# A change to a kernel

A Trainium2 kernel in raw Bass. Each change is traced through the code before it is run; then its result is given, and at the end why.

## The inputs

From the reference program:

~~~python
kernel_name = 'mk_seq_postln_d2_jaxref_r8_8be355'
~~~

The reference program's inputs, by name, type and shape:

~~~text
L0_attn_x: float32 [16, 256, 128]
L0_attn_Wqkv: float32 [128, 384]
L0_attn_Wo: float32 [128, 128]
L0_attn_bo: float32 [128]
L0_ffn_router_weight: float32 [128, 8]
L0_ffn_gate_up_proj: float32 [8, 128, 256]
L0_ffn_gate_up_proj_bias: float32 [8, 256]
L0_ffn_down_proj: float32 [8, 128, 128]
L0_ffn_down_proj_bias: float32 [8, 128]
L1_attn_Wq: float32 [256, 128]
L1_attn_Wk: float32 [256, 128]
L1_attn_Wv: float32 [128, 128]
L1_attn_Wo: float32 [128, 128]
L1_ffn_gate_w: float32 [8, 128]
L1_ffn_ln_gamma: float32 [128]
L1_ffn_ln_beta: float32 [128]
L1_ffn_fc1s: float32 [8, 512, 128]
L1_ffn_b1s: float32 [8, 512]
L1_ffn_fc2s: float32 [8, 128, 512]
L1_ffn_b2s: float32 [8, 128]
~~~

## The kernel

This version passes the check below. Parts that the changes do not touch are left out, as marked.

~~~python
from contextlib import ExitStack
import concourse.bass as bass
from concourse import mybir
F32 = mybir.dt.float32
BF16 = mybir.dt.bfloat16
ALU = mybir.AluOpType
ACT = mybir.ActivationFunctionType
I32 = mybir.dt.int32
U16 = mybir.dt.uint16
AX_X = mybir.AxisListType.X
P = 128
NB, T, C = 16, 256, 128
NTOK = NB * T
NTILE = NTOK // P
H, HD = 16, 8
HV = HD + 1
VW = 32
F1 = 4 * C
W1 = 2 * F1 + 4 + C
CH = 512
NCH = NTOK // CH
FD = 16
E = 8
ALPHA, LIMIT = 1.702, 7.0
CAP = NTOK // E
ROUNDS = 13
SLOTA, SLOTB = 16, 32
YBUFS = 3
UNIT = 512
HALF = NTILE // 2
NUNIT = (2 * P * HALF + E * (UNIT - 1)) // UNIT
WX = 2 * P + 4
# ... lines 33 to 38 stand in the diff
DEN_EPS = 1e-12
NPART = 3
BUFS1, AHEAD1 = 4, 2
NLOAD1 = 6
PART_ORDER = ((0, 1, 2), (2, 1, 0))
SLOT_RUNS = {"q": ((0, 0, 3), (3, 0, 2), (5, 0, 1)), "k": ((0, 0, 3), (3, 1, 2), (5, 2, 1))}
MID_HI_LO = (1, 0, 2)
NSTORE = 4
RUNS0 = {"q": ((0, 0, 4), (4, 0, 2)), "k": ((0, 0, 2), (2, 0, 4))}
UH = 8
NU = NB * H // UH
EPS = 1e-5
RSQRT_SEED = 0x5F3759DF
BIG = 1e30
QROWS = 7
SROWS = 6 * HD + QROWS + 3
BUFS = 8
LEAD = 3
NLOAD0 = 8
XBUFS = 4
AHEAD = 2
def after(eng, sem, n):
    if isinstance(n, int) and n <= 0:
        return
    eng.wait_ge(sem, n)
class Semaphores:
    def __init__(self, nc):
        self.nc, self.taken = nc, []
    def __enter__(self):
        return self
    def release(self):
        self.nc.clear_and_free_semaphores(self.taken)
    def take(self, name):
        self.taken.append(self.nc.alloc_semaphore(name))
        return self.taken[-1]
    def __exit__(self, *exc):
        if exc[0] is None:
            self.nc.clear_and_free_semaphores(self.taken)
            self.nc.all_engine_barrier()
def settled(eng, sem, n, gate):
    after(eng, sem, n)
    if not isinstance(n, int):
        eng.sem_inc(gate, 1)
def layer0_attention(nc, io, xn, norm, consts):
    scratch = [nc.dram_tensor(f"scratch0_{n}", [NCH, NSTORE, P, CH], BF16, kind="Internal").ap() for n in "qk"]
    with ExitStack() as keep:
        v_all = keep.enter_context(nc.sbuf_tensor("v_all0", [P, NTILE, H, HV], F32))
        wo = keep.enter_context(nc.sbuf_tensor("wo0", [P, P], F32))
        bo = keep.enter_context(nc.sbuf_tensor("bo0", [P, 1, C], F32))
        stacks = [keep.enter_context(nc.sbuf_tensor(f"{n}st0", [P, BUFS, 4, T], BF16)) for n in "qk"]
        project_layer0(nc, io, scratch, stacks, v_all, wo, bo, xn, consts)
        attend_softmax(nc, io, stacks, scratch, v_all, xn, norm, consts, wo, bo)
def load_stacks(sp, b, stacks, scratch, done, names="qk"):
    s, t0 = 2 * b % BUFS, T * (b % 2)
    for name in names:
        st, sc = stacks["qk".index(name)], scratch["qk".index(name)]
        src = sc[b // 2, :, :, :].rearrange("s (d h) t -> (s d) h t", h=H)
        for m in range(2):
            for s0, part, n in RUNS0[name]:
                r0 = 64 * m + HD * s0
                sp.dma_start(st[r0:r0 + HD * n, s:s + 2, :, :].rearrange("p s i t -> p (s i) t"),
                             src[HD * part:HD * (part + n), m:H:2, t0:t0 + T]).then_inc(done, 16)
def project_layer0(nc, io, scratch, stacks, v_all, wo, bo, xn, consts):
    with ExitStack() as ctx:
        def sb(name, shape, dt=F32):
            return ctx.enter_context(nc.sbuf_tensor(name, shape, dt))
        def ps(name, shape, dt=F32):
            return ctx.enter_context(nc.psum_tensor(name, shape, dt))
        phase = consts["semaphores"]
        def sem(name):
            return phase.take(name)
        ident, ident_bf = consts["ident"], consts["ident_bf"]
        tri4, upper, ones_sq = consts["tri4"], consts["upper"], consts["ones_sq"]
        xc = sb("xc", [P, XBUFS, CH])
        crow = sb("crow", [P, 2, T], BF16)
        wqk = sb("wqk", [P, 4, P])
        wv = sb("wv", [P, P])
        rot = sb("rot", [P, 2, 1, T])
        tri_f = sb("tri_f", [P, P])
# ... lines 118 to 284 left out
                nc.gpsimd.tensor_copy(stack_rows[1][:, 3 * BUFS:4 * BUFS, :], crow[:, 1:2, :].to_broadcast([P, BUFS, T])).then_inc(s_rows2, 1)
                for u in range(2):
                    chunk(0, u)
                with pool.Fori(1, NCH // 2 - 1) as k:
                    for u in range(2):
                        chunk(k, u)
                chunk(NCH // 2 - 1, 0)
def picked_experts(nc, stacks, scratch, v_all, xn, stats, norm, consts):
    ident, upper, ones_sq = consts["ident"], consts["upper"], consts["ones_sq"]
    picked, done_d = consts["picked"], consts["downs"]
    with ExitStack() as ctx:
        def sb(name, shape, dt=F32):
            return ctx.enter_context(nc.sbuf_tensor(f"m0_{name}", shape, dt))
        def ps(name, shape, dt=F32):
            return ctx.enter_context(nc.psum_tensor(f"m0_{name}", shape, dt))
        phase = consts["picks"]
        def sem(name):
            return phase.take(f"m0_{name}")
        wr, wall, wd, bd, sel, desc, reset, units_of, sizes, third = [consts["later"][n] for n in (
            "wr", "wall", "wd0", "bd0", "sel", "desc", "reset", "units_of", "sizes", "third")]
        wqk, wv = consts["later"]["wqk1"], consts["later"]["wv1"]
        bdr = sb("bdr", [P, C])
        bdp = sb("bdp", [P, 3, C], BF16)
        bdq = sb("bdq", [P, 4, C], BF16)
        minus = sb("minus", [P, P], BF16)
        shift = sb("shift", [P, NTILE])
        lg = sb("lg", [P, 2, HALF, E])
        mask = sb("mask", [P, 2, 2 * HALF, E])
        ra = [sb(f"route{i}", [P, HALF, E]) for i in range(2)]
        rs = [sb(f"pick{i}", [P, HALF, 1]) for i in range(4)]
        gap = sb("gap", [P, 2, HALF, 1])
        total = sb("total", [P, HALF, 1])
        wk = sb("wk", [P, 2, NTILE])
        both = sb("both", [P, 2, HALF, E])
        tot, upto, begin = [sb(n, [P, E, HALF]) for n in ("tot", "upto", "begin")]
        full, nun, uend, ustart = sb("full", [P, E, 4]), sb("nun", [P, E, 1]), sb("uend", [P, E]), sb("ustart", [P, E, 1])
        where = sb("where", [P, 1, HALF, E])
        found = sb("found", [P, 2, HALF, E])
        place = sb("place", [P, 2, HALF, 1])
        idx = sb("idx", [P, 2, NTILE], I32)
        past = sb("past", [P, NUNIT, E])
        owner = sb("owner", [P, NUNIT, 1])
        expert = sb("expert", [P, 2 * NUNIT], I32)
        ones8 = sb("ones8", [P, E])
        xin = sb("xin", [P, XIN, CH])
        xT = sb("xT", [P, 2, CH])
        wbuf = sb("wbuf", [P, WBUFS, WX])
        gatec, upc, glu, act = [sb(n, [P, 2, CH]) for n in ("gatec", "upc", "glu", "act")]
        empty = sb("empty", [P, CH])
        ob = sb("ob", [P, OBUFS, CH])
        got = sb("got", [P, GBUFS, 2, CH])
        bns = sb("bns", [P, NTILE, 6])
        ve2, t2, rstd2, shift2 = [sb(n, [P, NTILE]) for n in ("ve2", "t2", "rstd2", "shift2")]
        x2T = sb("x2T", [P, 2, CH])
        parts = sb("parts", [P, 8, 3, CH], BF16)
        ps_x = [ps(f"ps_x{i}", [P, CH]) for i in range(2)]
        ps_g = [ps(f"ps_g{i}", [P, CH]) for i in range(2)]
        ps_u = [ps(f"ps_u{i}", [P, CH]) for i in range(2)]
        ps_d = [ps(f"ps_d{i}", [P, CH]) for i in range(2)]
        ps_qk, ps_v = ps_g + ps_u, ps_d[0]
        s_x1 = sem("tile_normalised")
        s_x1a = sem("tile_normalised_by_act")
        s_x1p = sem("tile_normalised_by_pool")
        s_sh = sem("shift_ready")
        s_inv = sem("spread_inverted")
        s_xp = sem("x_transposed")
        s_xT = sem("x_rows_copied")
        s_lg = sem("logits_ready")
        s_lk = sem("logits_kept")
        s_rt = sem("routing_step")
        s_ro = sem("runner_up_compared")
        s_ra = sem("routing_exp_done")
        s_sel = sem("picks_marked")
        s_pre = sem("picks_counted")
        s_idx = sem("places_found")
        s_eu = sem("unit_experts_found")
        s_bnd = sem("bounds_ready")
        s_bd = sem("down_bias_split")
        s_min = sem("minus_identity_ready")
        s_empty = sem("zeros_ready")
        s_clear = [sem(f"picked_rows_cleared{i}") for i in range(2)]
        s_sc = [sem(f"picks_scattered{i}") for i in range(2)]
        s_xin = [sem(f"unit_loaded{i}") for i in range(XIN)]
        s_up = sem("unit_transposed")
        s_ux = sem("unit_rows_copied")
        s_wb = sem("unit_weights_copied")
        s_g = sem("gate_ready")
        s_u = sem("up_ready")
        s_gc = sem("gate_clipped")
        s_uc = sem("up_clipped")
        s_gl = sem("glu_done")
        s_act = sem("activation_ready")
        s_dn = sem("unit_reduced")
        s_ob = sem("unit_copied")
        s_ost = [sem(f"unit_stored{i}") for i in range(OBUFS)]
        s_got = [sem(f"picks_gathered{i}") for i in range(GBUFS)]
        s_y = sem("pick_added")
        s_bn = sem("row_stats_taken")
        s_ag = sem("row_stats_merged")
        s_iv = sem("spread2_inverted")
        s_sh2 = sem("shift2_ready")
        s_x2 = sem("tile2_normalised")
        s_x2a = sem("tile2_normalised_by_act")
        s_x2p = sem("x2_transposed")
        s_x2T = sem("x2_rows_copied")
        s_q = sem("qk_projected")
        s_hi = sem("hi_done")
        s_r1 = sem("hi_subtracted")
        s_mid = sem("mid_done")
        s_r2 = sem("mid_subtracted")
        s_lo = sem("lo_done")
        s_vp = sem("v_projected")
        s_vc = sem("v_copied")
        s_ones = sem("ones_set")
        s_store = [sem(f"parts_stored{i}") for i in range(8)]
        s_first = sem("first_stacks_loaded")
        NU2 = 2 * NUNIT
        def part(c, i, level):
            return parts[:, 4 * (c % 2) + i, PART_ORDER[i // 2][level], :]
        def unit_rows(store, n):
            u = n % NUNIT
            return store[n // NUNIT][UNIT * u:UNIT * u + UNIT, :].rearrange("(p j) c -> p (j c)", j=4)
        def inversions(c):
            return (1, 1, 2, 2, 3, 4, 5, 6)[c]
        consts["layer0"].release()
        with nc.Block() as block:
            @block.sync
            def _(sp):
                def clear(n):
                    sp.dma_start(unit_rows(picked, n), empty[:, :]).then_inc(s_clear[n // NUNIT], 16)
                def load(n):
                    if n % NUNIT == 0:
                        sp.wait_ge(s_sc[n // NUNIT], 32 * HALF)
                    after(sp, s_up, n - XIN + 1)
                    sp.dma_start(xin[:, n % XIN, :], unit_rows(picked, n)).then_inc(s_xin[n % XIN], 16)
                def store(n):
                    sp.wait_ge(s_ob, n + 1)
                    sp.dma_start(unit_rows(done_d, n), ob[:, n % OBUFS, :]).then_inc(s_ost[n % OBUFS], 16)
                sp.wait_ge(s_empty, 1)
                for n in range(NU2):
                    clear(n)
                for n in range(NU2 + XIN - 1):
                    if n < NU2:
                        load(n)
                    if n >= XIN - 1:
                        store(n - XIN + 1)
                for c in range(NCH):
                    for i in range(4):
                        n = 4 * (c % 2) + i
                        sp.wait_ge(s_lo, 4 * c + i + 1)
                        half = P * (i % 2)
                        dst = scratch[i // 2][c, :, half:half + P, :].rearrange("s p t -> p s t")
                        sp.dma_start(dst, parts[:, n, :, :]).then_inc(s_store[n], 16)
                    if c == 2:
                        for n in range(4):
                            sp.wait_ge(s_store[n], 16)
                    if 2 <= c < 2 + 2 * AHEAD1:
                        load_slot(sp, (c - 2) // 2, stacks, scratch, s_first, "qk"[c % 2])
                for n in range(8):
                    sp.wait_ge(s_store[n], 16 * (NCH // 2))
                sp.wait_ge(s_first, 16 * AHEAD1 * NLOAD1)
            @block.tensor
            def _(pe):
                def turn(c):
                    pe.wait_ge(s_x1, 2 * c + 2)
                    pe.wait_ge(s_x1a, c + 1)
                    pe.wait_ge(s_x1p, c + 1)
                    after(pe, s_xT, c - 1)
                    for t in range(4):
                        last = nc.tensor.transpose(ps_x[c % 2][:, t * P:(t + 1) * P], xn[:, 4 * c + t, :], ident[:, :])
                    last.then_inc(s_xp, 1)
                def logits(c):
                    pe.wait_ge(s_xT, c + 1)
                    for t in range(4):
                        col = E * (4 * c % HALF + t)
                        last = nc.tensor.matmul(ps_g[4 * c // HALF][:, col:col + E], xT[:, c % 2, t * P:(t + 1) * P], wr[:, 0:E],
                                                start=True, stop=True)
                    last.then_inc(s_lg, 1)
                def prefix(h):
                    pe.wait_ge(s_sel, h + 1)
                    for i, left in enumerate((upper, ones_sq)):
                        last = nc.tensor.matmul(ps_u[h][:, P * i:P * i + P], left[:, :], both[:, h, :, :].rearrange("p t e -> p (t e)"),
                                                start=True, stop=True)
                    last.then_inc(s_pre, 1)
                def turn_unit(n):
                    pe.wait_ge(s_xin[n % XIN], 16 * (n // XIN) + 16)
                    if n < 2:
                        pe.wait_ge(s_xT, NCH)
                    after(pe, s_ux, n - 1)
                    for j in range(4):
                        last = nc.tensor.transpose(ps_x[n % 2][:, j * P:(j + 1) * P], xin[:, n % XIN, j * P:(j + 1) * P], ident[:, :])
                    last.then_inc(s_up, 1)
                def expand(n):
                    w = wbuf[:, n % WBUFS, :]
                    pe.wait_ge(s_ux, n + 1)
                    pe.wait_ge(s_wb, n + 1)
                    if n < 2:
                        pe.wait_ge(s_lk, n + 1)
                        pe.wait_ge(s_idx, n + 1)
                    after(pe, s_gc, n - 1)
                    nc.tensor.matmul(ps_g[n % 2][:, :], w[:, 0:P], xT[:, n % 2, :], start=True, stop=True).then_inc(s_g, 1)
                    after(pe, s_uc, n - 1)
                    nc.tensor.matmul(ps_u[n % 2][:, :], w[:, P:2 * P], xT[:, n % 2, :], start=True, stop=True).then_inc(s_u, 1)
                def reduce(n):
                    if n == 0:
                        pe.wait_ge(s_bd, 9)
                    if n % NUNIT == 0:
                        pe.wait_ge(s_eu, n // NUNIT + 1)
                    after(pe, s_ob, n - 1)
                    e = pe.value_load(expert[0:1, n:n + 1], min_val=0, max_val=E - 1)
                    nc.tensor.matmul(ps_d[n % 2][:, :], sel[:, bass.ds(e, 1), :].bitcast(BF16), bdq[:, :, :],
                                     start=True, stop=False, skip_group_check=True)
                    pe.wait_ge(s_act, n + 1)
                    for j in range(4):
# ... lines 499 to 571 left out
            def _(ve):
                done = [0]
                def step(ins):
                    done[0] += 1
                    ins.then_inc(s_rt, 1)
                    ve.wait_ge(s_rt, done[0])
                def normalise(c):
                    for t in range(4 * c, 4 * c + 2):
                        nc.vector.tensor_scalar(xn[:, t, :], xn[:, t, :], stats[:, t, 0:1], norm.rstd[:, t:t + 1],
                                                ALU.subtract, ALU.mult).then_inc(s_x1, 1)
                def make_shift(h):
                    nc.vector.scalar_tensor_tensor(shift[:, h], stats[:, h, 0], -1.0, norm.rstd[:, h], ALU.mult, ALU.mult).then_inc(s_sh, 1)
                def wide(x):
                    return x[:, :, :].to_broadcast([P, HALF, E])
                def mark_picks(h):
                    order = desc[:, :].rearrange("p (o e) -> p o e", o=1).to_broadcast([P, HALF, E])
                    m1, k1, m2, k2 = rs
                    first, second = mask[:, h, 0:HALF, :], mask[:, h, HALF:2 * HALF, :]
                    ve.wait_ge(s_lg, 4 * h + 4)
                    nc.vector.tensor_copy(lg[:, h, :, :], ps_g[h][:, 0:P].rearrange("p (t e) -> p t e", e=E)).then_inc(s_lk, 1)
                    ve.wait_ge(s_lk, h + 1)
                    step(nc.vector.reduce_max(m1[:, :, :], lg[:, h, :, :], AX_X))
                    step(nc.vector.tensor_tensor(ra[0][:, :, :], lg[:, h, :, :], wide(m1), ALU.is_ge))
                    step(nc.vector.tensor_tensor(ra[0][:, :, :], ra[0][:, :, :], order, ALU.mult))
                    step(nc.vector.reduce_max(k1[:, :, :], ra[0][:, :, :], AX_X))
                    step(nc.vector.tensor_tensor(first, ra[0][:, :, :], wide(k1), ALU.is_equal))
                    step(nc.vector.scalar_tensor_tensor(ra[1][:, :, :], first, -BIG, lg[:, h, :, :], ALU.mult, ALU.add))
                    step(nc.vector.reduce_max(m2[:, :, :], ra[1][:, :, :], AX_X))
                    nc.vector.tensor_tensor(gap[:, h, :, :], m2[:, :, :], m1[:, :, :], ALU.subtract).then_inc(s_ro, 1)
                    step(nc.vector.tensor_tensor(ra[0][:, :, :], ra[1][:, :, :], wide(m2), ALU.is_ge))
                    step(nc.vector.tensor_tensor(ra[0][:, :, :], ra[0][:, :, :], order, ALU.mult))
                    step(nc.vector.reduce_max(k2[:, :, :], ra[0][:, :, :], AX_X))
                    step(nc.vector.tensor_tensor(second, ra[0][:, :, :], wide(k2), ALU.is_equal))
                    nc.vector.tensor_tensor(both[:, h, :, :], first, second, ALU.add).then_inc(s_sel, 1)
                def weigh_picks(h):
                    here = slice(HALF * h, HALF * h + HALF)
                    ve.wait_ge(s_ra, h + 1)
                    step(nc.vector.tensor_scalar(total[:, :, :], gap[:, h, :, :], 1.0, None, ALU.add))
                    step(nc.vector.reciprocal(wk[:, 0, here], total[:, :, 0]))
                    step(nc.vector.tensor_tensor(wk[:, 1, here], gap[:, h, :, 0], wk[:, 0, here], ALU.mult))
                def place_picks(h):
                    ve.wait_ge(s_pre, h + 1)
                    seen = ps_u[h][:, 0:P].rearrange("p (t e) -> p t e", e=E)
                    per_tile = ps_u[h][:, P:2 * P].rearrange("p (t e) -> p e t", e=E)
                    flat = "p e t -> p (e t)"
                    step(nc.vector.tensor_copy(tot[:, :, :], per_tile))
                    step(nc.vector.tensor_tensor_scan(upto[:, :, :].rearrange(flat), reset[:, :], tot[:, :, :].rearrange(flat), 0.0,
                                                      ALU.mult, ALU.add))
                    step(nc.vector.tensor_tensor(full[:, :, :], upto[:, :, HALF - 1:HALF].to_broadcast([P, E, 4]), sizes[:, :, :], ALU.is_gt))
                    step(nc.vector.reduce_sum(nun[:, :, :], full[:, :, :], AX_X))
                    step(nc.vector.tensor_tensor_scan(uend[:, :], ones8[:, :], nun[:, :, 0], 0.0, ALU.mult, ALU.add))
                    step(nc.vector.tensor_tensor(ustart[:, :, 0], uend[:, :], nun[:, :, 0], ALU.subtract))
                    step(nc.vector.tensor_tensor(begin[:, :, :], upto[:, :, :], tot[:, :, :], ALU.subtract))
                    step(nc.vector.scalar_tensor_tensor(begin[:, :, :], ustart[:, :, :].to_broadcast([P, E, HALF]), float(UNIT), begin[:, :, :],
                                                        ALU.mult, ALU.add))
                    step(nc.vector.tensor_tensor(where[:, 0, :, :], seen, begin[:, :, :].rearrange("p e t -> p t e"), ALU.add))
                    step(nc.vector.tensor_tensor(found[:, :, :, :], mask[:, h, :, :].rearrange("p (k t) e -> p k t e", k=2),
                                                 where[:, :, :, :].to_broadcast([P, 2, HALF, E]), ALU.mult))
                    step(nc.vector.reduce_sum(place[:, :, :, :].rearrange("p k t o -> p (k t) o"),
                                              found[:, :, :, :].rearrange("p k t e -> p (k t) e"), AX_X))
                    nc.vector.tensor_scalar(idx[:, :, HALF * h:HALF * h + HALF], place[:, :, :, 0], -1.0, None, ALU.add).then_inc(s_idx, 1)
                    step(nc.vector.tensor_tensor(past[:, :, :], uend[:, :].rearrange("p (o e) -> p o e", o=1).to_broadcast([P, NUNIT, E]),
                                                 units_of[:, :, :], ALU.is_le))
                    step(nc.vector.reduce_sum(owner[:, :, :], past[:, :, :], AX_X))
                    nc.vector.tensor_scalar(expert[:, NUNIT * h:NUNIT * h + NUNIT], owner[:, :, 0], E - 1.0, None, ALU.min).then_inc(s_eu, 1)
                def clip_gate(n):
                    u = n % 2
                    ve.wait_ge(s_g, n + 1)
                    after(ve, s_gl, n - 1)
                    nc.vector.tensor_scalar(gatec[:, u, :], ps_g[u][:, :], wbuf[:, n % WBUFS, 2 * P:2 * P + 1], LIMIT, ALU.add, ALU.min)\
                        .then_inc(s_gc, 1)
                def clip_up(n):
                    u, w = n % 2, wbuf[:, n % WBUFS, :]
                    ve.wait_ge(s_u, n + 1)
                    after(ve, s_act, n - 1)
                    nc.vector.tensor_scalar(upc[:, u, :], ps_u[u][:, :], w[:, 2 * P + 1:2 * P + 2], w[:, 2 * P + 2:2 * P + 3], ALU.min, ALU.max)\
                        .then_inc(s_uc, 1)
                def activate(n):
                    u = n % 2
                    ve.wait_ge(s_gl, n + 1)
                    ve.wait_ge(s_uc, n + 1)
                    after(ve, s_dn, n - 1)
                    nc.vector.scalar_tensor_tensor(act[:, u, :], upc[:, u, :], wbuf[:, n % WBUFS, 2 * P + 3:2 * P + 4], glu[:, u, :],
                                                   ALU.add, ALU.mult).then_inc(s_act, 1)
                def add_picks(c):
                    ve.wait_ge(s_got[c % GBUFS], 128 * (c // GBUFS) + 128)
                    for k in range(2):
                        for t in range(4):
                            after(ve, s_y, 8 * c + t + 1 if k else 0)
                            y = xn[:, 4 * c + t, :]
                            nc.vector.scalar_tensor_tensor(y, got[:, c % GBUFS, k, t * P:(t + 1) * P], wk[:, k, 4 * c + t:4 * c + t + 1], y,
                                                           ALU.mult, ALU.add).then_inc(s_y, 1)
                def row_stats(c):
                    ve.wait_ge(s_y, 8 * c + 8)
                    for t in range(4 * c, 4 * c + 4):
                        nc.vector.bn_stats(bns[:, t, :], xn[:, t, :]).then_inc(s_bn, 1)
                def merge_rows(c):
                    ve.wait_ge(s_bn, 4 * c + 4)
                    for t in range(4 * c, 4 * c + 4):
                        nc.vector.bn_aggr(stats[:, t, :], bns[:, t, :]).then_inc(s_ag, 1)
                def invert(c0, c1):
                    h = slice(4 * c0, 4 * c1)
                    ve.wait_ge(s_ag, 4 * c1)
                    invert_root(nc, ve, s_iv, stats[:, h, 1], ve2[:, h], t2[:, h], rstd2[:, h], 12 * (inversions(c1 - 1) - 1))
                    nc.vector.scalar_tensor_tensor(shift2[:, h], stats[:, h, 0], -1.0, rstd2[:, h], ALU.mult, ALU.mult).then_inc(s_sh2, 1)
                def normalise_next(c):
                    for t in range(4 * c, 4 * c + 2):
                        nc.vector.tensor_scalar(xn[:, t, :], xn[:, t, :], stats[:, t, 0:1], rstd2[:, t:t + 1],
                                                ALU.subtract, ALU.mult).then_inc(s_x2, 1)
                def lo(c, i):
                    ve.wait_ge(s_r2, 4 * c + i + 1)
                    after(ve, s_store[4 * (c % 2) + i], 16 * (c // 2))
                    nc.vector.tensor_copy(part(c, i, 2), ps_qk[i][:, :]).then_inc(s_lo, 1)
                for c in range(2):
                    normalise(c)
                make_shift(slice(0, norm.early))
                for c in range(2, 5):
                    normalise(c)
                norm.invert_rest(ve, s_inv)
                make_shift(slice(norm.early, NTILE))
                for c in range(5, NCH):
                    normalise(c)
                nc.vector.memset(ones8[:, :], 1.0).then_inc(s_rt, 1)
                done[0] += 1
                mark_picks(0)
                place_picks(0)
                mark_picks(1)
                for col, scale, add in ((1, -1.0, LIMIT), (2, -1.0, -LIMIT), (3, 1.0, 1.0)):
                    here = wall[:, :, 2 * P + col]
                    nc.vector.tensor_scalar(here, here, scale, add, ALU.mult, ALU.add).then_inc(s_bnd, 1)
                place_picks(1)
                weigh_picks(0)
                weigh_picks(1)
                for n in range(NU2):
                    clip_gate(n)
                    if n > 0:
                        activate(n - 1)
                    clip_up(n)
                    if n in COMBINE_AT:
                        add_picks(COMBINE_AT.index(n))
                    if n - 1 in COMBINE_AT:
                        row_stats(COMBINE_AT.index(n - 1))
                        merge_rows(COMBINE_AT.index(n - 1))
                    if n == NU2 - 3:
                        invert(0, 2)
                    if n == NU2 - 2:
                        normalise_next(0)
                    if n == NU2 - 1:
                        normalise_next(1)
                activate(NU2 - 1)
                add_picks(3)
                row_stats(3)
                merge_rows(3)
                invert(2, 4)
                for c in range(NCH):
                    if 2 <= c + 2 < 4:
                        normalise_next(c + 2)
                    for i in range(4):
                        lo(c, i)
                    if 4 <= c + 2 < NCH:
                        add_picks(c + 2)
                        row_stats(c + 2)
                        merge_rows(c + 2)
                        invert(c + 2, c + 3)
                        normalise_next(c + 2)
            @block.scalar
            def _(act_e):
                def normalise(c):
# ... lines 740 to 750 left out
                def take_weights(n):
                    if n == 0:
                        act_e.wait_ge(s_bnd, 3)
                    if n % NUNIT == 0:
                        act_e.wait_ge(s_eu, n // NUNIT + 1)
# ... lines 756 to 763 left out
                    after(act_e, s_u, n - 1)
                    nc.scalar.activation(xT[:, n % 2, :], ps_x[n % 2][:, :], ACT.Copy).then_inc(s_ux, 1)
                def gated(n):
                    act_e.wait_ge(s_gc, n + 1)
                    after(act_e, s_act, n - 1)
                    nc.scalar.activation(glu[:, n % 2, :], gatec[:, n % 2, :], ACT.Gelu_apprx_sigmoid).then_inc(s_gl, 1)
                def copy_out(n):
                    act_e.wait_ge(s_dn, n + 1)
                    after(act_e, s_ost[n % OBUFS], 16 * (n // OBUFS))
                    nc.scalar.activation(ob[:, n % OBUFS, :], ps_d[n % 2][:, :], ACT.Copy).then_inc(s_ob, 1)
                def normalise_next(c):
                    act_e.wait_ge(s_sh2, inversions(c))
                    for t in range(4 * c + 2, 4 * c + 4):
                        nc.scalar.activation(xn[:, t, :], xn[:, t, :], ACT.Identity, scale=rstd2[:, t:t + 1],
                                             bias=shift2[:, t:t + 1]).then_inc(s_x2a, 1)
                def copy_next(c):
                    act_e.wait_ge(s_x2p, c + 1)
                    after(act_e, s_vp, c - 1)
                    nc.scalar.activation(x2T[:, c % 2, :], ps_x[c % 2][:, :], ACT.Copy).then_inc(s_x2T, 1)
                def hi(c, i):
                    act_e.wait_ge(s_q, 4 * c + i + 1)
                    after(act_e, s_store[4 * (c % 2) + i], 16 * (c // 2))
                    nc.scalar.activation(part(c, i, 0), ps_qk[i][:, :], ACT.Copy).then_inc(s_hi, 1)
                def mid(c, i):
                    act_e.wait_ge(s_r1, 4 * c + i + 1)
                    nc.scalar.activation(part(c, i, 1), ps_qk[i][:, :], ACT.Copy).then_inc(s_mid, 1)
                def keep_v(c):
                    act_e.wait_ge(s_vp, c + 1)
                    act_e.wait_ge(s_ones, 1)
                    nc.scalar.activation(v_all[:, 4 * c:4 * c + 4, :, 0:HD],
                                         ps_v[:, :].rearrange("p (t h d) -> p t h d", t=4, h=H), ACT.Copy).then_inc(s_vc, 1)
                for c in range(4):
                    normalise(c)
                copy_x(0)
                for c in range(1, NCH):
                    if c + 3 < NCH:
                        normalise(c + 3)
                    copy_x(c)
                runner_up(0)
                runner_up(1)
                for n in range(WBUFS - 1):
                    take_weights(n)
                copy_unit(0)
                for n in range(NU2):
                    if n + 1 < NU2:
                        copy_unit(n + 1)
                    gated(n)
                    if n + WBUFS - 1 < NU2:
                        take_weights(n + WBUFS - 1)
                    if n >= 2:
                        copy_out(n - 2)
                    if n >= NU2 - 2:
                        normalise_next(n - NU2 + 2)
                copy_out(NU2 - 2)
                copy_next(0)
                copy_out(NU2 - 1)
                for c in range(NCH):
                    hi(c, 0)
                    hi(c, 1)
                    mid(c, 0)
                    hi(c, 2)
                    mid(c, 1)
                    hi(c, 3)
                    mid(c, 2)
                    if c + 1 < NCH:
                        if c + 1 >= 2:
                            normalise_next(c + 1)
                        copy_next(c + 1)
                    mid(c, 3)
                    keep_v(c)
            @block.gpsimd
            def _(pool):
                nc.gpsimd.memset(empty[:, :], 0.0).then_inc(s_empty, 1)
                def scatter(h):
                    pool.wait_ge(s_clear[h], 16 * NUNIT)
                    pool.wait_ge(s_idx, h + 1)
                    pool.wait_ge(s_x1, NCH * (h + 1))
                    pool.wait_ge(s_x1a, NCH // 2 * (h + 1))
# ... lines 842 to 847 stand in the diff
                    after(pool, s_y, 8 * (c - GBUFS) + 8)
# ... lines 849 to 854 stand in the diff
                def stored(n):
                    for i in range(OBUFS):
                        pool.wait_ge(s_ost[i], 16 * len(range(i, n, OBUFS)))
                for c in range(NCH):
                    t = 4 * c + 3
                    after(pool, s_inv, 12 if t >= norm.early else 0)
                    nc.gpsimd.tensor_scalar(xn[:, t, :], xn[:, t, :], stats[:, t, 0:1], norm.rstd[:, t:t + 1],
                                            ALU.subtract, ALU.mult).then_inc(s_x1p, 1)
                nc.gpsimd.tensor_copy(bdp[:, 0, :], bd[:, :]).then_inc(s_bd, 1)
                pool.wait_ge(s_bd, 1)
                nc.gpsimd.tensor_tensor(bdr[:, :], bd[:, :], bdp[:, 0, :], ALU.subtract).then_inc(s_bd, 1)
                pool.wait_ge(s_bd, 2)
                nc.gpsimd.tensor_copy(bdp[:, 1, :], bdr[:, :]).then_inc(s_bd, 1)
                pool.wait_ge(s_bd, 3)
                nc.gpsimd.tensor_tensor(bdp[:, 2, :], bdr[:, :], bdp[:, 1, :], ALU.subtract).then_inc(s_bd, 1)
                pool.wait_ge(s_bd, 4)
                for j in range(3):
                    nc.gpsimd.tensor_scalar(bdp[:, j, :], bdp[:, j, :], third[:, j:j + 1], None, ALU.mult).then_inc(s_bd, 1)
                pool.wait_ge(s_bd, 7)
                nc.gpsimd.tensor_tensor(bdp[:, 0, :], bdp[:, 0, :], bdp[:, 1, :], ALU.add).then_inc(s_bd, 1)
                pool.wait_ge(s_bd, 8)
                nc.gpsimd.tensor_tensor(bdq[:, :, :], bdp[:, 0:1, :].to_broadcast([P, 4, C]), bdp[:, 2:3, :].to_broadcast([P, 4, C]),
                                        ALU.add).then_inc(s_bd, 1)
                nc.gpsimd.tensor_scalar(minus[:, :], ident[:, :], -1.0, None, ALU.mult).then_inc(s_min, 1)
                scatter(0)
                scatter(1)
                nc.gpsimd.memset(v_all[:, :, :, HD:HV], 1.0).then_inc(s_ones, 1)
                stored(NUNIT)
                for c in range(4):
                    gather(c)
                stored(2 * NUNIT)
                for c in range(4, NCH):
                    gather(c)
def layer1_attention(nc, io, xn, stats, norm_in, norm_out, consts):
    scratch = [nc.dram_tensor(f"scratch1_{n}", [NCH, NPART, 2 * P, CH], BF16, kind="Internal").ap() for n in "qk"]
    with ExitStack() as keep:
        v_all = keep.enter_context(nc.sbuf_tensor("v_all1", [P, NTILE, H, HV], F32))
        stacks = [keep.enter_context(nc.sbuf_tensor(f"{n}st1", [P, BUFS1, UH, T], BF16)) for n in "qk"]
        wo = consts["later"]["wo1"]
        picked_experts(nc, stacks, scratch, v_all, xn, stats, norm_in, consts)
        attend_taylor(nc, stacks, scratch, v_all, xn, norm_out, consts, wo)
def load_slot(sp, u, stacks, scratch, done, names="qk"):
    h0, t0 = UH * (u % 2), T * ((u // 2) % 2)
    for name in names:
        st, sc = stacks["qk".index(name)], scratch["qk".index(name)]
        src = sc[u // 4, :, :, :].rearrange("s (d h) t -> (s d) h t", h=H)[:, h0:h0 + UH, t0:t0 + T]
        for s0, part, n in SLOT_RUNS[name]:
            sp.dma_start(st[FD * s0:FD * (s0 + n), u % BUFS1, :, :],
                         src[FD * part:FD * (part + n), :, :]).then_inc(done, 16)
def invert_seed(nc, ve, sem, var, x, t, out, base=0):
    nc.vector.tensor_scalar(x, var, EPS, None, ALU.add).then_inc(sem, 1)
    ve.wait_ge(sem, base + 1)
    nc.vector.tensor_scalar(t.bitcast(I32), x.bitcast(I32), 1, None, ALU.logical_shift_right).then_inc(sem, 1)
    ve.wait_ge(sem, base + 2)
    nc.vector.tensor_scalar(out.bitcast(I32), t.bitcast(I32), -1.0, float(RSQRT_SEED), ALU.mult, ALU.add).then_inc(sem, 1)
    ve.wait_ge(sem, base + 3)
def invert_refine(nc, ve, sem, x, t, out, turn, base=0):
    n = base + 3 * turn + 3
    nc.vector.tensor_tensor(t, out, out, ALU.mult).then_inc(sem, 1)
    ve.wait_ge(sem, n + 1)
    nc.vector.scalar_tensor_tensor(t, t, -0.5, x, ALU.mult, ALU.mult).then_inc(sem, 1)
    ve.wait_ge(sem, n + 2)
    nc.vector.scalar_tensor_tensor(out, t, 1.5, out, ALU.add, ALU.mult).then_inc(sem, 1)
    ve.wait_ge(sem, n + 3)
def invert_root(nc, ve, sem, var, x, t, out, base=0):
    invert_seed(nc, ve, sem, var, x, t, out, base)
    for turn in range(3):
        invert_refine(nc, ve, sem, x, t, out, turn, base)
def finish_layer1(nc, io, xn, stats, norm, consts):
    ident, F = consts["ident"], F1
    wgp, table, same, lower, slot, row, own, sel4, tilew, gb = [consts["later"][n] for n in (
        "wgp", "table", "same", "lower", "slot", "row", "own", "sel4", "tilew", "gb1")]
    NT = NTILE
    sum_d = nc.dram_tensor("sum", [NTOK, C], F32, kind="Internal").ap()
    rows_d = nc.dram_tensor("normed", [NTOK, ROW], F32, kind="Internal").ap()
    with ExitStack() as ctx:
        def sb(name, shape, dt=F32):
            return ctx.enter_context(nc.sbuf_tensor(f"c_{name}", shape, dt))
        def ps(name, shape):
            return ctx.enter_context(nc.psum_tensor(f"c_{name}", shape, F32))
        phase = consts["semaphores"]
        def sem(name):
            return phase.take(f"c_{name}")
# ... lines 938 to 950 left out
        before = sb("before", [P, 2])
# ... lines 952 to 983 left out
        s_sc = sem("scores_ready")
# ... lines 985 to 1035 left out
        with nc.Block() as block:
# ... lines 1037 to 1061 left out
            def _(pe):
# ... lines 1063 to 1069 left out
                def weigh(c):
# ... lines 1071 to 1075 left out
                    last.then_inc(s_sc, 1)
# ... lines 1077 to 1148 left out
            def _(ve):
                v, done = nc.vector, [0]
                def step(ins):
                    done[0] += 1
                    ins.then_inc(s_st, 1)
                    ve.wait_ge(s_st, done[0])
                v.tensor_copy(level[:, :], table[:, 0:4]).then_inc(s_st, 1)
                done[0] += 1
# ... lines 1157 to 1170 left out
                for r in range(ROUNDS):
# ... lines 1172 to 1175 left out
                    if r + 2 < ROUNDS:
                        v.tensor_scalar(base[:, :], table[:, 4 * r + 4:4 * r + 8], level[:, 3:4], None, ALU.add).then_inc(s_st, 1)
                        done[0] += 1
# ... lines 1179 to 1194 left out
                done[0] += 1
                step(v.tensor_copy(before[:, :], ps_c[:, 4:6]))
                v.scalar_tensor_tensor(before_sel[:, :], before[:, 1:2], need[:, 0:1], before[:, 0:1], ALU.min, ALU.add).then_inc(s_st, 1)
                done[0] += 1
# ... lines 1199 to 1209 left out
                done[0] += 1
# ... lines 1211 to 1269 left out
            def _(act):
                for c in range(NCH):
                    act.wait_ge(s_xp, c + 1)
                    after(act, s_sc, c - 1)
                    nc.scalar.activation(x3T[:, c % 2, :], ps_x[c % 2][:, :], ACT.Copy).then_inc(s_xT, 1)
                act.wait_ge(s_sc, NCH)
# ... lines 1276 to 1300 left out
            def _(pool):
# ... lines 1302 to 1311 left out
                def gather(e, parts=range(4)):
                    after(pool, s_yp, e - YBUFS + 1)
                    after(pool, s_kp, e - YBUFS + 1)
                    for a in parts:
                        nc.gpsimd.indirect_dma_start(out=y[:, e % YBUFS, a, :], out_offset=None, in_=rows_d,
                                                     in_offset=bass.IndirectOffsetOnAxis(ap=idx[:, a, e:e + 1], axis=0))\
                            .then_inc(s_y[e % YBUFS], 16)
                def scatter(e):
                    pool.wait_ge(s_ow, e + 1)
                    after(pool, s_sum, 64 * e)
                    for a in range(4):
                        nc.gpsimd.indirect_dma_start(out=sum_d,
                                                     out_offset=bass.IndirectOffsetOnAxis(ap=idx[:, a, e:e + 1], axis=0),
                                                     in_=o[:, e % 2, a, :], in_offset=None, compute_op=ALU.add)\
# ... lines 1326 to 1351 left out
        self.ve = ctx.enter_context(nc.sbuf_tensor(f"{name}_ve", [P, NTILE], F32))
# ... lines 1353 to 1379 left out
        def sem(name):
            return phase.take(f"a0_{name}")
# ... lines 1382 to 1747 left out
        def sem(name):
            return phase.take(f"a1_{name}")
# ... lines 1750 to 1978 left out
def program(nc, io):
    with ExitStack() as ctx:
        def sb(name, shape, dt=F32):
            return ctx.enter_context(nc.sbuf_tensor(name, shape, dt))
        xn = sb("xn", [P, NTILE, C])
# ... lines 1984 to 1986 left out
        consts["later"] = {
            "wr": sb("wr", [P, 32]), "sel": sb("sel", [P, E, P], U16), "desc": sb("desc", [P, E]), "wall": sb("wall", [P, E, WX]),
            "reset": sb("reset", [P, P]), "units_of": sb("units_of", [P, NUNIT, E]), "sizes": sb("sizes", [P, E, 4]), "third": sb("third", [P, 3]),
# ... lines 1990 to 1997 left out
        for name in ("picked", "downs"):
            consts[name] = [nc.dram_tensor(f"{name}{i}", [NUNIT * UNIT, C], F32, kind="Internal").ap() for i in range(2)]
# ... lines 2000 to 2005 left out
def kernel(**inputs):
# ... lines 2007 to 2044 left out
    host.update({
        "wr": np.pad(a["L0_ffn_router_weight"], ((0, 0), (0, 32 - E))), "wall": np.concatenate([gu.transpose(1, 0, 3, 2).reshape(C, E, 2 * P), bgu[:, :, [0, 1, 1, 1]]], axis=2),
        "reset": np.broadcast_to((np.arange(P) % HALF != 0).astype(f32), (P, P)),
        "units_of": np.broadcast_to(np.arange(NUNIT, dtype=f32)[:, None], (P, NUNIT, E)),
# ... lines 2049 to 2095 left out
~~~

## The check

Each version is built for the chip and then run in the instruction-level simulator with its race detector on. The run must end, and the outputs must be finite and agree with the reference within bounds. A version can fail by a data race, a semaphore race, a deadlock, NaN or inf, wrong values, a read of memory that it has not written, or a refusal by the build. The simulator fills memory that was never written with NaN and refuses most reads of bytes that still belong to an earlier tile.

## Change 1, to the kernel above

~~~diff
--- before.py
+++ after.py
@@ -33,6 +33,7 @@
 XIN, WBUFS, OBUFS, GBUFS = 6, 3, 3, 4
 FRONT_PREFIX = 5
 COMBINE_AT = (21, 24, 27)
+INFLIGHT = 3
 HOT_PARTS = ((0, 10), (10, SLOTB))
 OUT_SPLIT = ((0, 5, 3), (0, 5, 3), (4, 2, 2), (4, 3, 1))
 ROW = C + E
@@ -842,6 +843,7 @@
                     pool.wait_ge(s_x1p, NCH // 2 * (h + 1))
                     for t in range(HALF * h, HALF * h + HALF):
                         for k in range(2):
+                            after(pool, s_sc[h], 16 * (2 * (t - HALF * h) + k - INFLIGHT + 1))
                             nc.gpsimd.indirect_dma_start(out=picked[h], out_offset=bass.IndirectOffsetOnAxis(ap=idx[:, k, t:t + 1], axis=0),
                                                          in_=xn[:, t, :], in_offset=None, compute_op=ALU.bypass).then_inc(s_sc[h], 16)
                 def gather(c):
@@ -849,6 +851,8 @@
                     for k in range(2):
                         for t in range(4):
                             tile = 4 * c + t
+                            done = 16 * (4 * k + t - INFLIGHT + 1)
+                            after(pool, s_got[c % GBUFS], 128 * (c // GBUFS) + done if done > 0 else 0)
                             nc.gpsimd.indirect_dma_start(out=got[:, c % GBUFS, k, t * P:(t + 1) * P], out_offset=None, in_=done_d[c // 4],
                                                          in_offset=bass.IndirectOffsetOnAxis(ap=idx[:, k, tile:tile + 1], axis=0))\
                                 .then_inc(s_got[c % GBUFS], 16)
~~~

### Trace

1. The diff, hunk by hunk.
 - Hunk 1 adds the constant `INFLIGHT = 3`.
 - Hunk 2 puts a wait on `s_sc[h]` before each indirect store of `scatter(h)`. Buffers touched are `picked[h]`, `xn` and `idx`, all unchanged.
 - Hunk 3 puts a wait on `s_got[c % GBUFS]` before each indirect load of `gather(c)`, which fills `got[:, c % GBUFS, k, ...]` from `done_d[c // 4]`.
 - No tile, bank or shape changes.

2. Sizes. NTOK = 4096, NTILE = 32, HALF = 16, NCH = 8, GBUFS = 4, NUNIT = (4096 + 4088) // 512 = 15. In `scatter(h)` let j = 2 * (t - HALF * h) + k, so j runs 0..31. The wait value is 16 * (j - 2).

3. Scatter, first trips. j = 0, 1, 2 give -32, -16, 0, and `after` returns at `n <= 0`. j = 3 waits for 16, j = 4 for 32, j = 16 for 224, j = 31 for 464.

4. Can the pool block for ever? Before j it has issued j DMAs, worth 16 * j in total, and it asks for 16 * (j - 2). For j = 31 that is 464 of 496. The DMAs need nothing later from the pool. `load(n)` on sync still waits for `32 * HALF` = 512 = 32 * 16. No hang.

5. Which increments meet the wait at j = 3? DMAs 0, 1 and 2 have been issued with no wait between them, and each ends in `.then_inc(s_sc[h], 16)` on the same semaphore. The Trainium skill's DMA page says a DMA's 16 comes as +1 from each of 16 SDMA engines that finish independently, and on the software path all 16 post. A value of 16 can therefore be 16 from DMA 0, or 6 + 5 + 5 from the three.

6. Does issue from one queue fix the order? The same page says that completion is not ordered between DMAs, and that a wait for 16 * (k + 1) can pass before DMA k has landed when DMA k+1 shares the semaphore. That is exactly this case: `s_sc[h]` has three contributors outstanding and the wait asks for one DMA's worth. The wait is met by different increments. This suspicion does not close.

7. Middle trip, j = 16: 16 DMAs issued, total 256, wait 224. Earlier waits prove only counts, so any of the DMAs not yet landed may supply the missing units. The ambiguity persists.

8. Does the bad wait let data be misused? The scatter targets are distinct picked rows, `xn` is only read, and the consumer waits for the full 512. The clears are covered by `pool.wait_ge(s_clear[h], 16 * NUNIT)`. No new data overlap or wrong value follows; the fault lies in the semaphore alone.

9. Gather. i = 4 * k + t runs 0..7, done = 16 * (i - 2). For c = 0, i = 0..2 pass 0, i = 3 waits for 16, i = 7 for 80 of 112 issued. For c = 4 the base is 128: i = 3 waits for 144, i = 7 for 208 of 240. For c = 7 the values are the same on slot 3. No hang.

10. Is the base 128 settled for c = 4? `after(pool, s_y, 8 * (c - GBUFS) + 8)` waits for `add_picks(0)`, which itself waited for 128 on that slot, so the first round is complete. Within the round, however, i = 0, 1, 2 are outstanding together when 144 is asked. Same fault as in step 5.

11. Do printed waits elsewhere already rest on partial counts? `add_picks` asks 128 * (c // GBUFS) + 128, all eight. `s_xin`, `s_ost` and `s_store` are one per slot. At `c == 2`, `sp.wait_ge(s_store[n], 16)` comes after the second store, but that store followed `s_lo`, and `lo` had waited for `16 * (c // 2)` = 16, so the first store was finished. `s_clear` is waited on only for its full 240. These waits are unambiguous; the new ones are of another kind.

12. Weighing. Space, operands and data order are unchanged, and the counts are reachable. What is met first is the j = 3 wait in `scatter(0)`: 16 asked with three unordered DMAs on `s_sc[0]`. It is structural, present on every schedule that the race detector would examine. The forecast is a semaphore race. The remaining chance of passing is that the detector treats DMAs of one queue as finishing in order.

Verdict before the run: it fails with a semaphore race (chance of passing: 8 in 100).

### Result

The version failed with a semaphore race.

~~~text
SemaphoreRace: Pool (I-9212) waits for semaphore $185 m0_picks_scattered0 >= 16, which can be met by Pool (I-9203) (incremented it to 16) and also by Pool (I-9209) (incremented it to 48): on hardware the wait may pass after either.
~~~

## Trying a fix

Step 5 found it: `m0_picks_scattered0 >= 16` at I-9212 is the j = 3 wait; I-9203 and I-9209 (to 16, to 48) fit j = 0 and j = 2. Step 10's gather repeats it. Semaphores must rotate per in-flight DMA, with waits at both consumers adjusted.

~~~diff
--- before.py
+++ after.py
@@ -365,5 +365,5 @@
         s_empty = sem("zeros_ready")
         s_clear = [sem(f"picked_rows_cleared{i}") for i in range(2)]
-        s_sc = [sem(f"picks_scattered{i}") for i in range(2)]
+        s_sc = [sem(f"picks_scattered{i}") for i in range(INFLIGHT)]
         s_xin = [sem(f"unit_loaded{i}") for i in range(XIN)]
         s_up = sem("unit_transposed")
@@ -379,5 +379,5 @@
         s_ob = sem("unit_copied")
         s_ost = [sem(f"unit_stored{i}") for i in range(OBUFS)]
-        s_got = [sem(f"picks_gathered{i}") for i in range(GBUFS)]
+        s_got = [sem(f"picks_gathered{i}") for i in range(INFLIGHT)]
         s_y = sem("pick_added")
         s_bn = sem("row_stats_taken")
@@ -416,5 +416,6 @@
                 def load(n):
                     if n % NUNIT == 0:
-                        sp.wait_ge(s_sc[n // NUNIT], 32 * HALF)
+                        for i in range(INFLIGHT):
+                            sp.wait_ge(s_sc[i], 16 * len(range(i, 2 * HALF * (n // NUNIT + 1), INFLIGHT)))
                     after(sp, s_up, n - XIN + 1)
                     sp.dma_start(xin[:, n % XIN, :], unit_rows(picked, n)).then_inc(s_xin[n % XIN], 16)
@@ -656,5 +657,6 @@
                                                    ALU.add, ALU.mult).then_inc(s_act, 1)
                 def add_picks(c):
-                    ve.wait_ge(s_got[c % GBUFS], 128 * (c // GBUFS) + 128)
+                    for i in range(INFLIGHT):
+                        ve.wait_ge(s_got[i], 16 * len(range(i, 8 * c + 8, INFLIGHT)))
                     for k in range(2):
                         for t in range(4):
@@ -844,7 +846,8 @@
                     for t in range(HALF * h, HALF * h + HALF):
                         for k in range(2):
-                            after(pool, s_sc[h], 16 * (2 * (t - HALF * h) + k - INFLIGHT + 1))
+                            j = 2 * t + k
+                            after(pool, s_sc[j % INFLIGHT], 16 * (j // INFLIGHT))
                             nc.gpsimd.indirect_dma_start(out=picked[h], out_offset=bass.IndirectOffsetOnAxis(ap=idx[:, k, t:t + 1], axis=0),
-                                                         in_=xn[:, t, :], in_offset=None, compute_op=ALU.bypass).then_inc(s_sc[h], 16)
+                                                         in_=xn[:, t, :], in_offset=None, compute_op=ALU.bypass).then_inc(s_sc[j % INFLIGHT], 16)
                 def gather(c):
                     after(pool, s_y, 8 * (c - GBUFS) + 8)
@@ -852,9 +855,9 @@
                         for t in range(4):
                             tile = 4 * c + t
-                            done = 16 * (4 * k + t - INFLIGHT + 1)
-                            after(pool, s_got[c % GBUFS], 128 * (c // GBUFS) + done if done > 0 else 0)
+                            j = 8 * c + 4 * k + t
+                            after(pool, s_got[j % INFLIGHT], 16 * (j // INFLIGHT))
                             nc.gpsimd.indirect_dma_start(out=got[:, c % GBUFS, k, t * P:(t + 1) * P], out_offset=None, in_=done_d[c // 4],
                                                          in_offset=bass.IndirectOffsetOnAxis(ap=idx[:, k, tile:tile + 1], axis=0))\
-                                .then_inc(s_got[c % GBUFS], 16)
+                                .then_inc(s_got[j % INFLIGHT], 16)
                 def stored(n):
                     for i in range(OBUFS):
~~~

Each DMA first waits for every earlier DMA on its own semaphore, so no count mixes two in flight. Sync asks 176, 176, 160 for the first half and 352, 336, 336 for both; later increments follow the counted ones. The vector waits cover the first 8 * c + 8 DMAs. Every target is reachable, and the semaphore total stays six. The remaining risk is a use of either list in a left-out line. Chance of passing: 91 in 100.

The patched version passed the check.

The pass confirms that no wait of either loop now mixes DMAs in flight; the gather's half was not tested alone, and the patched version was not run on a chip. The patch cures the fault and keeps the limit of three. It gives up some overlap: the counts now run on from `scatter(0)` into `scatter(1)` and from one gather chunk to the next, where the change began each afresh. The risk in left-out lines did not show.

## Why change 1 failed

The deciding rule is the Trainium skill's DMA page: each of 16 engines posts its own +1, and DMAs in flight on one semaphore can fill each other's count. Before the change nothing asked for part of a batch: `load` waited for all 32 stores of a half, and `add_picks` for all eight loads of a chunk.

On a chip the data would very likely survive: the failing version's consumers still wait for full counts, 512 and `128 * (c // GBUFS) + 128`, and the new waits guard no buffer. Only the throttle loses its meaning (not run).

The trace in hindsight. The forecast was right, by the real cause. Step 5 decided it, and step 6 rightly refused queue order as a defence. The result settles step 12's doubt whether the checker takes DMAs of one queue as finishing in order: it does not. Step 10's second fault, in the gather, was not reached by the failing run; the patched version lacks it, since each gather waits for `16 * (j // INFLIGHT)` on its own semaphore. An increment that comes later on that semaphore is ordered after those that the wait counted, so the consumers' waits are safe as well. Step 8's claim of distinct target rows rests on constants whose contents are not printed.

To carry over. When a throttle wait is added among DMAs that share one semaphore, compare the value asked with everything issued on it so far; if it is less than the full total, different DMAs can meet it unless every DMA that the value does not count was issued only after the counted ones had finished.
